# A change to a kernel

A Trainium2 kernel in raw Bass. Each change is traced through the code before it is run; then its result is given, and at the end why.

## The inputs

From the reference program:

~~~python
kernel_name = 'mk_cond_resid_d1_seqx_r4_8c6c49'
_drawn_inputs = setup_inputs
def setup_inputs(seed: int=0):
    np.random.seed(seed)
    _w = jnp.asarray
    def _rec_inputs():
        import jax
        import jax.numpy as jnp
        _rk = jax.random.key(seed)
        x = -0.0002928 + 1 * jax.random.normal(jax.random.fold_in(_rk, 1), (64, 64, 256), jnp.float32)
        _lenS = 64 - jax.random.randint(jax.random.fold_in(_rk, 7), (64,), 0, max(1, 64 // 4) + 1, jnp.int32)
        _lenS2 = 64 - jax.random.randint(jax.random.fold_in(_rk, 8), (64,), 0, max(1, 64 // 4) + 1, jnp.int32)
        cond_256 = -0.106481 + 1.03144 * jax.random.normal(jax.random.fold_in(_rk, 11), (64, 64), jnp.float32)
        return (x, cond_256)
    x, cond_256 = _rec_inputs()
    def _L0_cond_setup():
        import jax, jax.numpy as jnp
        import numpy as np
        TOP_K = 2
        EPS = 1e-06
        B, S, H, G, E, M = (2, 512, 256, 64, 8, 512)
        key = jax.random.key(seed)
        ks = jax.random.split(key, 16)
        s_h = 1.0 / np.sqrt(H)
        s_g = 1.0 / np.sqrt(G)
        s_m = 1.0 / np.sqrt(M)
        return {'x': jax.random.normal(ks[0], (B, S, H), jnp.float32), 'genre_embed': jax.random.normal(ks[1], (B, 1, G), jnp.float32), 'rms_w': jnp.ones((H,), jnp.float32), 'wg_W': jax.random.normal(ks[2], (H, E), jnp.float32) * s_h, 'wg_b': jnp.zeros((E,), jnp.float32), 'gg_W': jax.random.normal(ks[3], (G, E), jnp.float32) * s_g, 'gg_b': jnp.zeros((E,), jnp.float32), 'W1': jax.random.normal(ks[4], (E, H, M), jnp.float32) * s_h, 'b1': jnp.zeros((E, M), jnp.float32), 'W2': jax.random.normal(ks[5], (E, M, M), jnp.float32) * s_m, 'b2': jnp.zeros((E, M), jnp.float32), 'W3': jax.random.normal(ks[6], (E, M, H), jnp.float32) * s_m, 'b3': jnp.zeros((E, H), jnp.float32)}
    _L0_cond_all = _L0_cond_setup()
    _L0_cond_in = {k: v for k, v in _L0_cond_all.items() if k in ('rms_w', 'wg_W', 'wg_b', 'gg_W', 'gg_b', 'W1', 'b1', 'W2', 'b2', 'W3', 'b3')}
    del _L0_cond_all
    return {'x': x, 'cond_256': cond_256, 'L0_cond_rms_w': _L0_cond_in['rms_w'], 'L0_cond_wg_W': _L0_cond_in['wg_W'], 'L0_cond_wg_b': _L0_cond_in['wg_b'], 'L0_cond_gg_W': _L0_cond_in['gg_W'], 'L0_cond_gg_b': _L0_cond_in['gg_b'], 'L0_cond_W1': _L0_cond_in['W1'], 'L0_cond_b1': _L0_cond_in['b1'], 'L0_cond_W2': _L0_cond_in['W2'], 'L0_cond_b2': _L0_cond_in['b2'], 'L0_cond_W3': _L0_cond_in['W3'], 'L0_cond_b3': _L0_cond_in['b3']}
def setup_inputs(seed=0):
    import zlib
    import numpy as np
    out = dict(_drawn_inputs(seed))
    spreads = {'L0_cond_rms_w': (1.0, 0.2),
     'L0_cond_wg_b': (0.0, 0.1),
     'L0_cond_gg_b': (0.0, 0.1),
     'L0_cond_b1': (0.0, 0.32),
     'L0_cond_b2': (0.0, 0.1),
     'L0_cond_b3': (0.0, 0.1)}
    factors = {}
    for name, (base, spread) in spreads.items():
        noise = np.random.default_rng([zlib.crc32(name.encode()), seed]).standard_normal(out[name].shape)
        drawn = base * np.exp(spread * noise) if base else spread * noise
        out[name] = jnp.asarray(drawn.astype(out[name].dtype))
    for name, factor in factors.items():
        out[name] = (out[name] * factor).astype(out[name].dtype)
    return out
~~~

## The kernel

This version passes the check below. Parts that the changes do not touch are left out, as marked.

~~~python
from contextlib import ExitStack
import concourse.bass as bass
from concourse import mybir
ALU = mybir.AluOpType
ACT = mybir.ActivationFunctionType
AX = mybir.AxisListType
RED = bass.bass_isa.ReduceOp
F32 = mybir.dt.float32
F16 = mybir.dt.float16
I32 = mybir.dt.int32
U32 = mybir.dt.uint32
P = 128
E = 8
H = 256
M = 512
N = 4096
J = N // P
G = 64
KH = H // P
KM = M // P
T = 256
SUB = T // P
TILES = (2 * N - E) // T + E
COLS = TILES * SUB
MAXT = N // T
RING = 3
GROUPS = TILES // RING
assert TILES % RING == 0
CHUNK = 2048
CHUNKS = 2 * E
WE = 2 * CHUNK
W1_AT, W3_AT, W2_AT = 0, KH * M, KH * M + KM * H
STAGES = 3
PRM = 12 + H
TOP_LOG = 15
WSCALE = float(2.0 ** 14)
EPS = 1e-6
# ... lines 38 to 61 stand in the diff
QUAD = 4
Q4 = J // 4
def build_moe(nc, x, small_in, cond_in, weights, b3, out):
    with ExitStack() as ctx:
        def sb(name, shape, dt):
            return ctx.enter_context(nc.sbuf_tensor(name, shape, dt))
        def sem(name):
            return ctx.enter_context(nc.semaphore(name))
        w_hi = sb("w_hi", [P, E * WE], F16)
        w_lo = sb("w_lo", [P, E * WE], F16)
        stage = sb("stage", [P, STAGES, CHUNK], F32)
        prm = sb("prm", [P, E, PRM], F32)
        area = sb("area", [P, J * H], F32)
        ident = sb("ident", [P, P], F32)
        tab_from = sb("tab_from", [P, COLS], I32)
# ... lines 77 to 82 stand in the diff
        cprm = sb("cprm", [P, RING, PRM], F32)
        behind = sb("behind", [P, P], F16)
        ones16 = sb("ones16", [P, P], F16)
        iota_r = sb("iota_r", [P, T], F16)
        iota_c = sb("iota_c", [P, TILES], F16)
        packed = sb("packed", [P, KH + KH * E + 2 * E * KM], F32)
        rmsw = packed[:, 0:KH]
        wg_in = packed[:, KH:KH + KH * E].rearrange("p (k e) -> p k e", k=KH)
        bias_in = packed[:, KH + KH * E:].rearrange("p (e c) -> p e c", e=E)
# ... lines 92 to 99 left out
        fsq = sb("fsq", [P, E, 3], F32)
# ... lines 101 to 103 left out
        expo = sb("expo", [P, E, 5], I32)
        scale = sb("scale", [P, E, 5], F32)
        inv_scale = sb("inv_scale", [P, E, 5], F32)
        bound = sb("bound", [P, E, 2], F32)
# ... lines 108 to 111 left out
        rank = sb("rank", [P, E], F32)
        small = sb("small", [P, 7, 16], F32)
        tokv = sb("tokv", [P, J], F32)
        k_tile = sb("k_tile", [P, MAXT], F32)
        i_tile = sb("i_tile", [P, TILES], F32)
        part, whole = small[:, 0, :], small[:, 1, :]
# ... lines 118 to 125 stand in the diff
            return area[:, at[0] - cols:at[0]]
        h1_32, h2_32 = take(KM * T), take(KM * T)
        h1_hi, h1_lo, h2_hi, h2_lo = (take(KM * T // 2).bitcast(F16) for _ in range(4))
        xg = take(RING * SUB * H).rearrange("p (s u h) -> p s u h", s=RING, u=SUB)
        xt_hi, xt_lo = (take(KH * T // 2).bitcast(F16) for _ in range(2))
        y32 = take(SUB * H)
        yb = take(RING * SUB * H).rearrange("p (s u h) -> p s u h", s=RING, u=SUB)
        assert at[0] == J * H
        x_sb = area[:, :].rearrange("p (j h) -> p j h", j=J)
        at[0] = 0
        gate, cand, oh1, oh2, upto = (take(E * J) for _ in range(5))
        second = take(E * J)
        ex = take(E * J + J)
# ... lines 139 to 144 stand in the diff
        slot_f = take(2 * J)
        slot_i = take(2 * J).bitcast(I32)
        part_i = take(2 * J).bitcast(I32)
        wt = take(2 * J)
        wt_h = take(2 * J)
        code, pad, pos_f, wsum = (take(COLS).rearrange("p (u t) -> p u t", u=SUB) for _ in range(4))
        tile16, row_f = take(J).bitcast(F16), take(2 * J)
        pairs = area[:, at[0]:at[0] + 2 * E * J]
        hot_c = take(BATCH * TILES).bitcast(F16).rearrange("p (r n c) -> p r n c", r=2, n=BATCH)
        hot_r = take(BATCH * T).bitcast(F16).rearrange("p (r n c) -> p r n c", r=2, n=BATCH)
        hot_q = take(3 * BATCH * TILES).bitcast(F16).rearrange("p (r n v c) -> p r n v c", r=2, n=BATCH, v=3)
        assert at[0] <= J * H
        def unread(first, n):
            return w_hi[:, first:first + n].bitcast(mybir.dt.bfloat16)
        def chunk_scale(q, a):
            which = 2 if q % 2 else a
            return scale[:, q // 2, which:which + 1]
# ... lines 162 to 171 stand in the diff
            return ap.rearrange("p (e j) -> p j e", e=E)
        def by_half(table):
            return table[:, :].rearrange("p (t u) -> p u t", u=SUB)
        def over_j(ap):
            return ap.unsqueeze(2).to_broadcast([P, E, J])
        def over_e(ap):
            return ap.unsqueeze(1).to_broadcast([P, E, J])
        bank = [ctx.enter_context(nc.psum_tensor(f"bank{b}", [P, 512], F32)) for b in range(8)]
        ps_gate, ps_genre = [bank[6][:, h * P:(h + 1) * P] for h in range(2)], bank[7][:, 0:E]
        ps_sums, ps_whole = bank[7][:, 16:19], bank[7][:, 32:48]
        ps_behind, ps_total = bank[4][:, 0:E * J], bank[4][:, E * J:2 * E * J]
        ps_slots = bank[3][:, 0:3 * COLS].rearrange("p (u c) -> p u c", u=SUB)
        ps_h = [[bank[0], bank[1]], [bank[2], bank[3]]]
        ps_x, ps_y = bank[4], bank[5]
        s_const = sem("s_const")
# ... lines 187 to 195 stand in the diff
        s_genre = sem("s_genre")
        s_gmm = sem("s_gmm")
        s_gts = sem("s_gts")
        s_gate = sem("s_gate")
# ... lines 200 to 206 stand in the diff
        s_whole = sem("s_whole")
        s_pool = sem("s_pool")
        s_wsc = sem("s_wsc")
# ... lines 210 to 226 left out
        s_xg = [sem(f"s_xg{s}") for s in range(RING)]
# ... lines 228 to 240 left out
        s_y = sem("s_y")
        s_add = sem("s_add")
# ... lines 243 to 252 stand in the diff
            for c in range(Q4):
                js = J // Q4
                if c == 1:
                    sp.dma_start(packed[:, :], small_in).then_inc(s_small, 16)
# ... lines 257 to 276 stand in the diff
            def link(ins):
                chain[0] += 1
                ins.then_inc(s_pool, 1)
                pool.wait_ge(s_pool, chain[0])
# ... lines 281 to 284 left out
            pool.memset(ones16[:, :], 1.0).then_inc(s_const, 1)
# ... lines 286 to 297 left out
            def power_of_two(to, exponent, square):
                link(pool.tensor_scalar(exponent, square.bitcast(I32), -0.5 * 2.0 ** -MANT, 1.5 * BIAS,
                                        ALU.mult, ALU.add))
                return pool.tensor_scalar(to.bitcast(I32), exponent, float(TOP_LOG), 2.0 ** MANT, ALU.add, ALU.mult)
            def inverse(to, exponent):
                return pool.tensor_scalar(to.bitcast(I32), exponent, -2.0 ** MANT,
                                          (2.0 * BIAS - TOP_LOG) * 2.0 ** MANT, ALU.mult, ALU.add)
            pool.iota(tokv[:, :], pattern=[[1, J]], base=-N // 2, channel_multiplier=J,
                      allow_small_or_imprecise_dtypes=True).then_inc(s_const, 1)
            pool.iota(k_tile[:, :], pattern=[[T, MAXT]], base=0, channel_multiplier=0,
# ... lines 308 to 333 stand in the diff
                pool.wait_ge(s_var, c + 1)
                js = slice(c * J // 4, (c + 1) * J // 4)
# ... lines 336 to 340 left out
            pool.tensor_scalar(xmax4, xmax_all, 4.0, None, ALU.mult)
            link(power_of_two(sx, xexpo, xmax_all))
# ... lines 343 to 349 stand in the diff
                for u in range(SUB):
                    pool.indirect_dma_start(
                        out=xg[:, s, u, :], out_offset=None, in_=x,
                        in_offset=bass.IndirectOffsetOnAxis(ap=rows[:, u:u + 1].bitcast(U32), axis=0),
                    ).then_inc(s_xg[s], 16)
            def copy_parameters(i, s):
                e = pool.value_load(etile[0:1, bass.ds(i, 1)], min_val=0, max_val=E - 1)
                pool.tensor_copy(cprm[:, s, :], prm[:, :, :].rearrange("p e c -> p (e c)")
                                 [:, bass.ds(e * PRM, PRM)]).then_inc(s_prm, 1)
# ... lines 359 to 365 left out
            def step(i, s, first=False, late=None, next2=True, next3=True):
                s2 = (s + 2) % RING
                copy_columns(cto[:, s, :], tab_to, i, s_idx)
                if next3:
                    pool.wait_ge(s_xp, i + 1)
                    copy_columns(cfrom[:, s, :], tab_from, i + 3, s_idx)
                    pool.wait_ge(s_idx, 2 * i + 2)
                    pool.sem_inc(s_own, 1)
                    gather(s, cfrom[:, s, :])
                else:
# ... lines 376 to 382 stand in the diff
                pool.sem_inc(s_own, 1)
                if not first:
                    pool.wait_ge(s_add, i * SUB * 16)
                    pool.sem_inc(s_own, 1)
                if next2:
# ... lines 388 to 394 stand in the diff
                    copy_parameters(i, i)
            pool.wait_ge(s_tab, 1)
            for i in range(2):
                copy_columns(cw[:, i, :], tab_w, i, s_cw)
            pool.wait_ge(s_out0, OUT_PARTS * 16)
            for i in range(PEELED):
                step(i, i % RING, first=(i == 0), late=PARAMETERS_AT.get(i))
# ... lines 402 to 407 left out
            pool.wait_ge(s_add, TILES * SUB * 16)
        @block.scalar
        def _(act):
# ... lines 411 to 417 left out
            def link(ins):
                chain[0] += 1
                ins.then_inc(s_act, 1)
                act.wait_ge(s_act, chain[0])
            def squares(q):
# ... lines 423 to 433 stand in the diff
                    act.activation(junk, staged(q)[:, a * HALF:(a + 1) * HALF], ACT.Square,
                                   accum_out=wsq[:, q // 2, 2 * (q % 2) + a:2 * (q % 2) + a + 1]).then_inc(s_wsq, 1)
            def weight_scales(e):
                act.wait_ge(s_sum, e + 1)
                if e == 0:
                    act.activation(whole, ps_whole, ACT.Copy).then_inc(s_whole, 1)
                act.activation(fsq[:, e, :], ps_sums, ACT.Copy)
                link(act.activation(expo[:, e, 0:3], ps_sums.bitcast(I32), ACT.Identity,
                                    scale=-0.5 * 2.0 ** -MANT, bias=act_bias[:, 0:1]))
                link(act.activation(scale[:, e, 0:3].bitcast(I32), expo[:, e, 0:3], ACT.Identity,
                                    scale=2.0 ** MANT, bias=act_bias[:, 1:2]))
                act.sem_inc(s_wsc, 1)
            def high_parts(q):
                for a in range(2):
                    half = staged(q)[:, a * HALF:(a + 1) * HALF]
                    ins = act.activation(w_hi[:, q * CHUNK + a * HALF:q * CHUNK + (a + 1) * HALF], half, ACT.Copy,
                                         scale=chunk_scale(q, a))
# ... lines 451 to 470 stand in the diff
            def activate(i, slot, layer):
                if layer == 0:
                    act.wait_ge(s_prm, i + 1)
                done, signal, to = ((s_l1, s_h1f, h1_32), (s_l2, s_h2f, h2_32))[layer]
                for b in range(2):
                    act.wait_ge(done, 2 * i + b + 1)
                    for a in range(2):
                        m = 2 * b + a
                        act.activation(to[:, m * T:(m + 1) * T], ps_h[layer][b][:, a * T:(a + 1) * T], ACT.Relu,
                                       bias=cprm[:, slot, 4 + 4 * layer + m:5 + 4 * layer + m],
                                       scale=cprm[:, slot, layer:layer + 1]).then_inc(signal, 1)
            def weigh(i, slot):
                act.wait_ge(s_y32, i + 2)
                act.wait_ge(s_cw, i + 1)
# ... lines 485 to 504 stand in the diff
            act.sem_inc(s_y, 1)
            x_high(0)
# ... lines 507 to 513 stand in the diff
            for s in range(RING):
                i = TILES - RING + s
                step(i, s, next1=i + 1 < TILES, next2=i + 2 < TILES)
        @block.vector
        def _(dve):
            chain = [0]
            def link(ins):
                chain[0] += 1
                ins.then_inc(s_dve, 1)
                dve.wait_ge(s_dve, chain[0])
            def low_parts(q):
                for a in range(2):
                    at_w = q * CHUNK + a * HALF
                    dve.wait_ge(s_whi, 2 * q + a + 1)
                    dve.scalar_tensor_tensor(
# ... lines 529 to 535 stand in the diff
            dve.wait_ge(s_const, 8)
            link(dve.tensor_scalar(tokv[P // 2:P, :], tokv[P // 2:P, :], 1.0, None, ALU.add))
            for k in range(2):
                dve.tensor_copy(values[:, k * J:(k + 1) * J, 0], tokv[:, :])
            def small_inputs():
                dve.wait_ge(s_small, 2 * 16)
                for k in range(KH):
                    for q in range(QUAD):
# ... lines 544 to 550 stand in the diff
                link(dve.tensor_reduce(part.rearrange("p (l e) -> p l e", l=2), bsq, AX.X, ALU.add))
                dve.tensor_scalar(part[:, 0:E], part[:, 0:E], 4.0, None, ALU.mult)
                link(dve.tensor_scalar(part[:, E:], part[:, E:], 2.0, None, ALU.mult))
            def variances(c):
                js = slice(c * J // 4, (c + 1) * J // 4)
                dve.wait_ge(s_ssq, (c + 1) * J // 4)
                dve.tensor_scalar(var[:, js], ssq[:, js], 1.0 / H, EPS, ALU.mult, ALU.add).then_inc(s_var, 1)
# ... lines 558 to 563 left out
            def gates_out(h):
                dve.wait_ge(s_gmm, KH * QUAD * (h + 1))
                dve.tensor_copy(gates_t[:, h, :], bank[4 + h][:, 0:P]).then_inc(s_gts, 1)
            for jq in range(Q4):
                for k in range(KH):
                    u = KH * jq + k
                    dve.wait_ge(s_xtp, u + 1)
                    if u >= XT:
                        dve.wait_ge(s_gmm, u - XT + 1)
                    dve.tensor_copy(xT[:, u % XT, :], bank[u % 4][:, :]).then_inc(s_xts, 1)
# ... lines 574 to 582 left out
                if jq == VARIANCES_AT[-1]:
                    dve.tensor_reduce(xmax, ssq[:, :], AX.X, ALU.max).then_inc(s_norm, 1)
# ... lines 585 to 604 left out
            dve.tensor_tensor(cand_ex[:, 0:E * J].rearrange("p (e j) -> p e j", e=E), ej(gate), over_e(m1),
                              ALU.subtract)
            dve.tensor_tensor(cand_ex[:, E * J:], m2, m1, ALU.subtract).then_inc(s_diff, 1)
            dve.tensor_tensor(sel16, oh1, oh2, ALU.add).then_inc(s_sel, 1)
            dve.wait_ge(s_cnt, 1)
            link(dve.tensor_tensor_scan(upto, restart[:, :], ps_total, 0.0, ALU.mult, ALU.add))
            count = ej(upto)[:, :, J - 1:J]
            link(dve.tensor_tensor(cmp_n.rearrange("p (e k) -> p e k", e=E), count.to_broadcast([P, E, MAXT]),
# ... lines 613 to 623 stand in the diff
            link(dve.tensor_reduce(slot_f.rearrange("p (k j) -> p k j", k=2),
                                   pairs.rearrange("p (k e j) -> p k j e", k=2, e=E), AX.X, ALU.add))
            link(dve.tensor_copy(slot_i, slot_f))
            dve.tensor_scalar(part_i, slot_i, T - 1, None, ALU.bitwise_and)
            link(dve.tensor_scalar(slot_i, slot_i, T.bit_length() - 1, None, ALU.logical_shift_right))
# ... lines 629 to 638 left out
            for b in range(2 * J // BATCH):
# ... lines 640 to 642 left out
                for n in range(BATCH):
                    at_n = b * BATCH + n
                    dve.tensor_scalar(hot_r[:, b % 2, n, :], iota_r[:, :], row_f[:, at_n:at_n + 1], None, ALU.is_equal)
                link(dve.tensor_tensor(hot_c[:, b % 2], iota_c[:, :].unsqueeze(1).to_broadcast([P, BATCH, TILES]),
                                       tile16[:, ns].unsqueeze(2).to_broadcast([P, BATCH, TILES]), ALU.is_equal))
                ins = dve.tensor_tensor(hot_q[:, b % 2],
                                        hot_c[:, b % 2].unsqueeze(2).to_broadcast([P, BATCH, 3, TILES]),
                                        values[:, ns, :].unsqueeze(3).to_broadcast([P, BATCH, 3, TILES]), ALU.mult)
# ... lines 651 to 657 stand in the diff
            inv = ps_slots.rearrange("p u (v t) -> p u v t", v=3)
            link(dve.tensor_scalar(pos_f, inv[:, :, 0, :], 0.0, None, ALU.is_gt))
            link(dve.scalar_tensor_tensor(code, inv[:, :, 0, :], float(N // 2), pos_f, ALU.add, ALU.subtract))
            link(dve.tensor_copy(by_half(tab_from), code))
            dve.sem_inc(s_from, 1)
            for q in range(2):
                low_parts(q)
            def tables():
# ... lines 666 to 669 left out
                dve.tensor_scalar(by_half(tab_w), wsum, 1.0 / WSCALE, None, ALU.mult).then_inc(s_tab, 1)
            def x_low(i):
                dve.wait_ge(s_xhi, i + 1)
                dve.scalar_tensor_tensor(xt_lo, ps_x[:, :], sx, xt_hi, ALU.mult, ALU.subtract).then_inc(s_xs, 1)
            def split(i, layer):
                full, half_done, signal = ((s_h1f, s_h1h, s_h1), (s_h2f, s_h2h, s_h2))[layer]
                h, hi, lo = ((h1_32, h1_hi, h1_lo), (h2_32, h2_hi, h2_lo))[layer]
                for b in range(2):
                    cols = slice(b * 2 * T, (b + 1) * 2 * T)
                    dve.wait_ge(full, 4 * i + 2 * b + 2)
                    dve.tensor_copy(hi[:, cols], h[:, cols]).then_inc(half_done, 1)
                    dve.wait_ge(half_done, 2 * i + b + 1)
                    dve.tensor_tensor(lo[:, cols], h[:, cols], hi[:, cols], ALU.subtract).then_inc(signal, 1)
            def finish(i, slot):
                dve.wait_ge(s_l3, i + 1)
                dve.wait_ge(s_y, 2 * i + 1)
                dve.scalar_tensor_tensor(
# ... lines 687 to 713 stand in the diff
            for s in range(RING):
                i = TILES - RING + s
# ... lines 716 to 724 stand in the diff
                    u = KH * jq + k
                    if u >= 4:
                        pe.wait_ge(s_xts, u - 3)
                    for d in range(4):
                        ins = nc.tensor.transpose(bank[u % 4][:, d * P:(d + 1) * P],
                                                  x_sb[:, 4 * jq + d, k * P:(k + 1) * P], ident[:, :])
                    ins.then_inc(s_xtp, 1)
            def gates(jq):
                q = jq % QUAD
                for k in range(KH):
# ... lines 735 to 741 left out
                    ins.then_inc(s_gmm, 1)
# ... lines 743 to 745 left out
            def weight_sums(e):
                pe.wait_ge(s_wsq, 4 * (e + 1))
                if e == 0:
                    pe.wait_ge(s_norm, 1)
                    nc.tensor.matmul(ps_whole, ones32[:, :], part, start=True, stop=True)
                else:
                    pe.wait_ge(s_wsc, e)
                nc.tensor.matmul(ps_sums, ones32[:, :], wsq[:, e, 0:3], start=True, stop=False)
# ... lines 754 to 760 stand in the diff
            nc.tensor.matmul(ps_genre, cond_s, ggw_s, start=True, stop=True).then_inc(s_genre, 1)
            for jq in range(1, Q4):
                transposes(jq)
                gates(jq - 1)
                if jq == QUAD + 1:
# ... lines 766 to 777 stand in the diff
                    for u in range(SUB):
                        ins = nc.tensor.matmul(ps_slots[:, u, :], hot_r[:, b % 2, n, u * P:(u + 1) * P],
                                               hot_q[:, b % 2, n].rearrange("p v c -> p (v c)"),
# ... lines 781 to 788 stand in the diff
                    pe.wait_ge(s_xs, i)
                for k in range(KH):
                    for u in range(SUB):
                        ins = nc.tensor.transpose(ps_x[:, k * T + u * P:k * T + (u + 1) * P],
# ... lines 793 to 796 left out
            def layer(w, first, chunks, parts, banks, signal):
                hi, lo = parts
                for m in range(KM):
                    for k in range(chunks):
                        at_w = first + k * M + m * P
                        cols = slice(k * T, (k + 1) * T)
                        for n, (wp, xp) in enumerate(((w_hi, hi), (w_hi, lo), (w_lo, hi))):
                            ins = nc.tensor.matmul(
                                banks[m // 2][:, (m % 2) * T:(m % 2 + 1) * T], wp[:, bass.ds(w + at_w, P)],
                                xp[:, cols], start=(k == 0 and n == 0), stop=(k == chunks - 1 and n == 2))
                    if m % 2:
# ... lines 808 to 814 stand in the diff
                pe.wait_ge(s_h1, 2 * i + 2)
                layer(w, W2_AT, KM, (h1_hi, h1_lo), ps_h[1], s_l2)
            def layer3(i, w):
                pe.wait_ge(s_h2, 2 * i + 2)
                pe.wait_ge(s_y32, i + 1)
                for u in range(SUB):
                    for k in range(KM):
# ... lines 822 to 828 left out
            def step(i, s, turn, sums=None, next1=True, next2=True):
                w = weights_at(i)
                layer2(i, w)
                if sums is not None:
                    weight_sums(sums)
                if next1:
                    layer1(i + 1, weights_at(i + 1))
# ... lines 836 to 843 stand in the diff
            for i in range(PEELED):
                step(i, i % RING, i // RING, sums=SUMS_AT.get(i))
            wait_lows(pe, CHUNKS - 1)
            with pe.Fori(PEELED // RING, GROUPS - 1, 1) as g:
                for s in range(RING):
                    step(g * RING + s, s, g)
            for s in range(RING):
                i = TILES - RING + s
                step(i, s, GROUPS - 1, next1=i + 1 < TILES, next2=i + 2 < TILES)
def kernel(x, cond_256, L0_cond_rms_w, L0_cond_wg_W, L0_cond_wg_b, L0_cond_gg_W, L0_cond_gg_b,
# ... lines 854 to 866 left out
    packed = np.concatenate([
# ... lines 868 to 884 left out
~~~

## The check

Each version is built for the chip and then run in the instruction-level simulator with its race detector on. The run must end, and the outputs must be finite and agree with the reference within bounds. A version can fail by a data race, a semaphore race, a deadlock, NaN or inf, wrong values, a read of memory that it has not written, or a refusal by the build. The simulator fills memory that was never written with NaN and refuses most reads of bytes that still belong to an earlier tile. The race detector takes semaphore waits and drains, with what follows from them, as order. Queue order serves between TensorE's matmuls and transposes, except in the row-tile case below; on another engine it does not order a compute instruction's write after an earlier compute instruction's read, whatever the distance. It also counts as data races, when nothing orders them, two engines on one PSUM bank and 32-partition quadrant, reads included; two matmuls from different row tiles of one tiling mode into one bank and quadrant; and two Pool instructions in which different Q7 cores both read or both write the same 16 partitions, the cores being counted from each operand's start partition. A wait on an engine's compute instruction covers its earlier compute instructions. Most reads of SBUF or PSUM bytes last written under another tensor's name are refused, padding included.

## Change 1, to the kernel above

~~~diff
--- before.py
+++ after.py
@@ -38,24 +38,27 @@
 FAR = 1 << 20
 BATCH = 8
 HALF = CHUNK // 2
-PEELED = 3 * RING
-EARLY = 5
-SQUARED = 12
-GUEST = {3: ("lo", 2), 4: ("lo", 3), 5: ("lo", 4), 6: ("lo", 5), 7: ("hi", 5), 8: ("lo", 6), 9: ("hi", 6),
-         10: ("lo", 7), 11: ("hi", 7)}
-RINGED = {0: (0, 1, None), 1: (1, 1, None), 2: (2, 1, None), 12: (0, 2, 0), 13: (1, 2, 1), 14: (2, 2, 2),
-          15: (0, 3, 12)}
-BEHIND = {5: 7, 6: 9, 7: 11}
-LOWS_AT = {0: (4, 5), 1: (6, 7), 2: (8, 9), 3: (10, 11, 12), 4: (13,), 5: (14, 15)}
-SQUARES_AT = {0: (12, 13), 1: (14,), 4: (15,)}
-HIGHS_AT = {2: 5, 3: 6, 5: 7}
-SUMS_AT = {2: 6, 5: 7}
-PARAMETERS_AT = {1: 5, 4: 6, 5: 7}
-assert max(LOWS_AT) < PEELED and sorted(GUEST | RINGED) == list(range(CHUNKS))
-assert all(2 * e + 1 in sum((LOWS_AT[i] for i in LOWS_AT if i <= e - 2), ()) for e in range(2, E))
-SUMS_AFTER_BATCH = {1: 2, 4: 3, 7: 4}
+PEELED = 7 * RING
+T_FIRST = 2 * N // T // E
+FRONT = 2
+PACE = 3
+PLACES = 6
+PLACE = [0 if q == CHUNKS - 1 else q % PLACES for q in range(CHUNKS)]
+BEFORE = [max([p for p in range(q) if PLACE[p] == PLACE[q]], default=None) for q in range(CHUNKS)]
+LOWS_AT, SQUARES_AT, SUMS_AT, HIGHS_AT, PARAMETERS_AT = {0: 2, 1: 3}, {}, {}, {}, {}
+for rank in range(FRONT, E):
+    begin = PACE * (rank - FRONT)
+    SQUARES_AT.update({begin: 2 * rank, begin + 1: 2 * rank + 1})
+    SUMS_AT[begin + 2] = rank
+    HIGHS_AT.update({begin + 2: 2 * rank, begin + 3: 2 * rank + 1})
+    LOWS_AT.update({begin + 3: 2 * rank, begin + 4: 2 * rank + 1})
+    PARAMETERS_AT[begin + 3] = rank
+    assert begin + 4 <= T_FIRST * rank - 2
+assert max(LOWS_AT) < PEELED
+SUMS_BEHIND_BATCH = 4
 OUT_PARTS = 8
 WARM_START = 24
+WARM_TILES = 56
 BIAS, MANT = 127, 23
 VARIANCES_AT = (1, 2, 3, 4)
 XT = 4
@@ -77,6 +80,7 @@
         tab_to = sb("tab_to", [P, COLS], I32)
         tab_w = sb("tab_w", [P, COLS], F32)
         etile = sb("etile", [P, TILES], I32)
+        order = sb("order", [P, E], I32)
         cfrom = sb("cfrom", [P, RING, SUB], I32)
         cto = sb("cto", [P, RING, SUB], I32)
         cw = sb("cw", [P, RING, SUB], F32)
@@ -118,8 +122,8 @@
         xmax, xmax_all = small[:, 2, 0:1], small[:, 3, 0:1]
         xmax4, xexpo = small[:, 3, 1:2], small[:, 4, 2:3].bitcast(I32)
         sx, inv_sx = small[:, 4, 0:1], small[:, 4, 1:2]
-        ntile, tend = small[:, 5, 0:E], small[:, 5, E:2 * E]
-        ones8, genre = small[:, 6, 0:E], small[:, 6, E:2 * E]
+        ntile, first_slot = small[:, 5, 0:E], small[:, 5, E:2 * E]
+        tile_end, genre = small[:, 6, 0:E], small[:, 6, E:2 * E]
         at = [0]
         def take(cols):
             at[0] += cols
@@ -139,6 +143,8 @@
         sel16 = take(E * J // 2).bitcast(F16)
         cmp_n = take(E * MAXT)
         cmp_t = take(TILES * E)
+        above, at_rank, weighed = (take(E * E).rearrange("p (a b) -> p a b", a=E) for _ in range(3))
+        key, rank_of, order_f = (take(E) for _ in range(3))
         et_f = take(TILES)
         cand_ex = take(E * J + J)
         m1, m2, r1, rs = (take(J) for _ in range(4))
@@ -162,10 +168,11 @@
         xT = w_hi[:, E * WE - XT * 4 * 2 * P:].bitcast(F32).rearrange("p (r c) -> p r c", r=XT)
         gates_t = w_lo[:, 0:4 * P].bitcast(F32).rearrange("p (h c) -> p h c", h=2)
         def staged(q):
-            if q in GUEST:
-                part, e = GUEST[q]
-                return (w_hi if part == "hi" else w_lo)[:, e * WE:(e + 1) * WE].bitcast(F32)
-            return stage[:, RINGED[q][0], :]
+            place = PLACE[q]
+            if place < STAGES:
+                return stage[:, place, :]
+            part, e = ((w_lo, 7), (w_hi, 7), (w_lo, 6))[place - STAGES]
+            return part[:, e * WE:(e + 1) * WE].bitcast(F32)
         def ej(ap):
             return ap.rearrange("p (e j) -> p e j", e=E)
         def je(ap):
@@ -187,9 +194,9 @@
         s_cid = sem("s_cid")
         s_small = sem("s_small")
         s_x = [sem(f"s_x{c}") for c in range(Q4)]
-        s_w = [sem(f"s_w{c}") for c in range(STAGES)]
+        s_w = [sem(f"s_w{c}") for c in range(PLACES)]
         s_out0 = sem("s_out0")
-        s_b3 = sem("s_b3")
+        s_b3 = [sem(f"s_b3{e}") for e in range(E)]
         s_wgs = sem("s_wgs")
         s_xtp = sem("s_xtp")
         s_xts = sem("s_xts")
@@ -200,7 +207,7 @@
         s_ssq = sem("s_ssq")
         s_var = sem("s_var")
         s_pow = sem("s_pow")
-        s_guest = [sem(f"s_guest{q}") for q in GUEST]
+        s_order = sem("s_order")
         s_wsq = sem("s_wsq")
         s_sum = sem("s_sum")
         s_act = sem("s_act")
@@ -243,10 +250,7 @@
         def wait_lows(engine, q):
             engine.wait_ge(s_low, 2 * (q + 1))
         def wait_staged(engine, q):
-            if q in GUEST:
-                engine.wait_ge(s_guest[q - STAGES], 16)
-            else:
-                engine.wait_ge(s_w[RINGED[q][0]], 16 * RINGED[q][1])
+            engine.wait_ge(s_w[PLACE[q]], 16 * PLACE[:q + 1].count(PLACE[q]))
         block = ctx.enter_context(nc.Block())
         @block.sync
         def _(sp):
@@ -257,20 +261,20 @@
                 sp.dma_start(area[:, c * js * H:(c + 1) * js * H],
                              x.rearrange("(p j) h -> p (j h)", p=P)[:, c * js * H:(c + 1) * js * H])\
                   .then_inc(s_x[c], 16)
-            for q in range(CHUNKS):
-                if q in GUEST:
-                    if q == 11:
-                        sp.wait_ge(s_gmm, KH * Q4)
-                    sp.dma_start(staged(q), weights[q]).then_inc(s_guest[q - STAGES], 16)
-                else:
-                    if RINGED[q][2] is not None:
-                        wait_lows(sp, RINGED[q][2])
-                    sp.dma_start(staged(q), weights[q]).then_inc(s_w[RINGED[q][0]], 16)
-                if q == SQUARED - 1:
-                    sp.dma_start(prm[:, :, 12:PRM], b3.unsqueeze(0).to_broadcast([P, E, H])).then_inc(s_b3, 16)
-                    for n in range(OUT_PARTS):
-                        rows = slice(n * N // OUT_PARTS, (n + 1) * N // OUT_PARTS)
-                        sp.dma_start(out[rows, :], x[rows, :]).then_inc(s_out0, 16)
+            for n in range(OUT_PARTS):
+                rows = slice(n * N // OUT_PARTS, (n + 1) * N // OUT_PARTS)
+                sp.dma_start(out[rows, :], x[rows, :]).then_inc(s_out0, 16)
+            sp.wait_ge(s_order, 1)
+            for e in range(E):
+                label = sp.value_load(order[0:1, e:e + 1], min_val=0, max_val=E - 1)
+                for q in (2 * e, 2 * e + 1):
+                    if q == PLACES:
+                        sp.wait_ge(s_xg[1], SUB * 16)
+                    if BEFORE[q] is not None:
+                        wait_lows(sp, BEFORE[q])
+                    sp.dma_start(staged(q), weights[bass.ds(label * 2 + q % 2, 1), :, :].rearrange("c p f -> (c p) f"))\
+                      .then_inc(s_w[PLACE[q]], 16)
+                sp.dma_start(prm[:, e, 12:PRM], b3[bass.ds(label, 1), :].to_broadcast([P, H])).then_inc(s_b3[e], 16)
         @block.gpsimd
         def _(pool):
             chain = [0]
@@ -308,26 +312,28 @@
                       allow_small_or_imprecise_dtypes=True).then_inc(s_const, 1)
             pool.iota(i_tile[:, :], pattern=[[1, TILES]], base=0, channel_multiplier=0,
                       allow_small_or_imprecise_dtypes=True).then_inc(s_const, 1)
-            def parameters(first, n):
-                es = slice(first, first + n)
-                one, two = bound[:, es, 0], bound[:, es, 1]
-                w1_sq, w2_sq = fsq[:, es, 0], fsq[:, es, 2]
-                pool.wait_ge(s_wsc, first + n)
+            def parameters(e):
+                label = pool.value_load(order[0:1, e:e + 1], min_val=0, max_val=E - 1)
+                one, two = bound[:, e, 0:1], bound[:, e, 1:2]
+                w1_sq, w2_sq = fsq[:, e, 0:1], fsq[:, e, 2:3]
+                pool.wait_ge(s_wsc, e + 1)
+                pool.wait_ge(s_b3[e], 16)
                 link(pool.tensor_scalar(one, w1_sq, xmax4, None, ALU.mult))
-                link(pool.tensor_tensor(one, one, whole[:, es], ALU.add))
+                link(pool.tensor_tensor(one, one, whole[:, bass.ds(label, 1)], ALU.add))
                 link(pool.tensor_tensor(two, one, w2_sq, ALU.mult))
-                link(pool.tensor_tensor(two, two, whole[:, E + first:E + first + n], ALU.add))
-                link(power_of_two(scale[:, es, 3:5], expo[:, es, 3:5], bound[:, es, :]))
-                link(inverse(inv_scale[:, es, :], expo[:, es, :]))
-                c1, c2, c3 = (prm[:, es, c] for c in range(3))
-                s1, s3, s2, sh1, sh2 = (scale[:, es, c] for c in range(5))
-                inv_s1, inv_s3, inv_s2, inv_sh1, inv_sh2 = (inv_scale[:, es, c] for c in range(5))
+                link(pool.tensor_tensor(two, two, whole[:, bass.ds(label + E, 1)], ALU.add))
+                link(power_of_two(scale[:, e, 3:5], expo[:, e, 3:5], bound[:, e, :]))
+                link(inverse(inv_scale[:, e, :], expo[:, e, :]))
+                c1, c2, c3 = (prm[:, e, c:c + 1] for c in range(3))
+                s1, s3, s2, sh1, sh2 = (scale[:, e, c:c + 1] for c in range(5))
+                inv_s1, inv_s3, inv_s2, inv_sh1, inv_sh2 = (inv_scale[:, e, c:c + 1] for c in range(5))
                 pool.tensor_scalar(c1, sh1, inv_sx, None, ALU.mult)
                 pool.tensor_tensor(c2, sh2, inv_sh1, ALU.mult)
                 pool.tensor_tensor(c3, inv_sh2, inv_s3, ALU.mult)
-                for at, sh in ((4, sh1), (8, sh2)):
-                    bias = prm[:, es, at:at + 4]
-                    link(pool.tensor_tensor(bias, bias, sh.unsqueeze(2).to_broadcast([P, n, 4]), ALU.mult))
+                for at, sh in ((0, sh1), (KM, sh2)):
+                    link(pool.tensor_tensor(prm[:, e, 4 + at:4 + at + KM],
+                                            packed[:, bass.ds(label * (2 * KM) + (KH + KH * E + at), KM)],
+                                            sh.to_broadcast([P, KM]), ALU.mult))
                 pool.tensor_tensor(c1, c1, inv_s1, ALU.mult)
                 return pool.tensor_tensor(c2, c2, inv_s2, ALU.mult)
             def inverse_rms(c):
@@ -343,7 +349,9 @@
             link(inverse(inv_sx, xexpo))
             pool.memset(prm[:, :, 3:4], 0.0).then_inc(s_sx, 1)
             pool.wait_ge(s_whole, 1)
-            link(parameters(0, EARLY))
+            pool.wait_ge(s_order, 1)
+            for e in range(FRONT):
+                link(parameters(e))
             def copy_columns(to, table, i, signal):
                 pool.tensor_copy(to, table[:, bass.ds(i * SUB, SUB)]).then_inc(signal, 1)
             def gather(s, rows):
@@ -376,7 +384,7 @@
                     last = TILES - RING
                     pool.wait_ge(s_idx, 2 * last + (i - last) + 1)
                 if late is not None:
-                    link(parameters(late, 1))
+                    link(parameters(late))
                 if next2:
                     copy_parameters(i + 2, s2)
                 pool.wait_ge(s_y, 2 * i + 3)
@@ -388,7 +396,6 @@
                     copy_columns(cw[:, s2, :], tab_w, i + 2, s_cw)
                 add_rows(i, s)
             pool.wait_ge(s_from, 1)
-            pool.wait_ge(s_b3, 16)
             for i in range(RING):
                 gather(i, tab_from[:, i * SUB:(i + 1) * SUB])
                 if i < 2:
@@ -423,11 +430,8 @@
                 wait_staged(act, q)
                 for a in range(2):
                     n = 2 * q + a
-                    if q < 2 * EARLY:
+                    if q < 2 * FRONT:
                         junk = unread(n * HALF, HALF)
-                    elif q < SQUARED:
-                        act.wait_ge(s_wsq, n - 3)
-                        junk = unread((n - 4) * HALF, HALF)
                     else:
                         act.wait_ge(s_wsq, n)
                         junk = unread_late[:, :]
@@ -451,20 +455,14 @@
                     ins.then_inc(s_whi, 1)
             act.wait_ge(s_const, 8)
             act.wait_ge(s_ssq, J)
-            for q in range(4):
-                squares(q)
             act.wait_ge(s_diff, 1)
             act.activation(ex, cand_ex, ACT.Exp).then_inc(s_exp, 1)
-            for e in range(EARLY):
+            for q in range(2 * FRONT):
+                squares(q)
+            for e in range(FRONT):
                 weight_scales(e)
-                if e == EARLY - 1:
-                    act.wait_ge(s_wsq, 2 * SQUARED)
                 high_parts(2 * e)
                 high_parts(2 * e + 1)
-                if 2 * e + 4 < SQUARED:
-                    squares(2 * e + 4)
-                    squares(2 * e + 5)
-            weight_scales(EARLY)
             def x_high(i):
                 act.wait_ge(s_xp, i + 1)
                 act.activation(xt_hi, ps_x[:, :], ACT.Copy, scale=sx).then_inc(s_xhi, 1)
@@ -485,20 +483,20 @@
                 for u in range(SUB):
                     act.activation(yb[:, slot, u, :], y32[:, u * H:(u + 1) * H], ACT.Copy,
                                    scale=cw[:, slot, u:u + 1]).then_inc(s_y, 1)
-            def step(i, s, squared=(), late=None, next1=True, next2=True):
+            def step(i, s, squared=None, high=None, next1=True, next2=True):
                 activate(i, s, 1)
                 if next1:
                     activate(i + 1, (s + 1) % RING, 0)
                 if next2:
                     x_high(i + 2)
-                for q in squared:
-                    squares(q)
-                if late is not None:
-                    if late > EARLY:
-                        weight_scales(late)
-                    wait_lows(act, BEHIND[late])
-                    high_parts(2 * late)
-                    high_parts(2 * late + 1)
+                if high is not None:
+                    if high % 2 == 0:
+                        weight_scales(high // 2)
+                    if high // 2 == E - 1:
+                        wait_lows(act, 10)
+                    high_parts(high)
+                if squared is not None:
+                    squares(squared)
                 weigh(i, s)
             act.wait_ge(s_from, 1)
             act.wait_ge(s_sx, 1)
@@ -507,7 +505,7 @@
             activate(0, 0, 0)
             x_high(1)
             for i in range(PEELED):
-                step(i, i % RING, squared=SQUARES_AT.get(i, ()), late=HIGHS_AT.get(i))
+                step(i, i % RING, squared=SQUARES_AT.get(i), high=HIGHS_AT.get(i))
             with act.Fori(PEELED // RING, GROUPS - 1, 1) as g:
                 for s in range(RING):
                     step(g * RING + s, s)
@@ -529,7 +527,6 @@
                         w_lo[:, at_w:at_w + HALF], staged(q)[:, a * HALF:(a + 1) * HALF],
                         chunk_scale(q, a), w_hi[:, at_w:at_w + HALF], ALU.mult, ALU.subtract)\
                         .then_inc(s_low, 1)
-            dve.memset(ones8, 1.0)
             link(dve.memset(wgs[:, :, :, :], 0.0))
             link(dve.memset(restart[:, :], 1.0))
             link(dve.memset(ej(restart[:, :])[:, :, 0:1], 0.0))
@@ -544,7 +541,6 @@
                         ins = dve.tensor_scalar(wgs[:, k, q, q * E:(q + 1) * E], wg_in[:, k, :], rmsw[:, k:k + 1],
                                                 None, ALU.mult)
                 ins.then_inc(s_wgs, 1)
-                dve.tensor_copy(prm[:, :, 4:12], bias_in)
                 bsq = bias_sq[:, 0:64].rearrange("p (l e c) -> p l e c", l=2, e=E)
                 link(dve.tensor_tensor(bsq, bias_in.rearrange("p e (l c) -> p l e c", l=2),
                                        bias_in.rearrange("p e (l c) -> p l e c", l=2), ALU.mult))
@@ -613,11 +609,21 @@
                                    k_tile[:, :].unsqueeze(1).to_broadcast([P, E, MAXT]), ALU.is_gt))
             link(dve.tensor_reduce(ntile, cmp_n.rearrange("p (e k) -> p e k", e=E), AX.X, ALU.add))
             link(dve.tensor_scalar(ntile, ntile, 1.0, None, ALU.max))
-            link(dve.tensor_tensor_scan(tend, ones8, ntile, 0.0, ALU.mult, ALU.add))
-            link(dve.tensor_tensor(ntile, tend, ntile, ALU.subtract))
-            link(dve.tensor_scalar(ntile, ntile, float(T), None, ALU.mult))
+            link(dve.scalar_tensor_tensor(key, ntile, float(E), rank[:, :], ALU.mult, ALU.add))
+            link(dve.tensor_tensor(above, key.unsqueeze(1).to_broadcast([P, E, E]),
+                                   key.unsqueeze(2).to_broadcast([P, E, E]), ALU.is_gt))
+            dve.tensor_tensor(weighed, above, ntile.unsqueeze(1).to_broadcast([P, E, E]), ALU.mult)
+            link(dve.tensor_reduce(rank_of, above, AX.X, ALU.add))
+            dve.tensor_tensor(at_rank, rank_of.unsqueeze(1).to_broadcast([P, E, E]),
+                              i_tile[:, 0:E].unsqueeze(2).to_broadcast([P, E, E]), ALU.is_equal)
+            link(dve.tensor_reduce(first_slot, weighed, AX.X, ALU.add))
+            link(dve.tensor_tensor(at_rank, at_rank, i_tile[:, 0:E].unsqueeze(1).to_broadcast([P, E, E]), ALU.mult))
+            dve.tensor_tensor(tile_end, first_slot, ntile, ALU.add)
+            link(dve.tensor_reduce(order_f, at_rank, AX.X, ALU.add))
+            dve.tensor_copy(order[:, :], order_f).then_inc(s_order, 1)
+            link(dve.tensor_scalar(first_slot, first_slot, float(T), None, ALU.mult))
             link(dve.tensor_tensor(upto, upto, ps_behind, ALU.add))
-            link(dve.tensor_tensor(ej(upto), ej(upto), over_j(ntile), ALU.add))
+            link(dve.tensor_tensor(ej(upto), ej(upto), over_j(first_slot), ALU.add))
             both = area[:, 2 * E * J:4 * E * J].rearrange("p (k c) -> p k c", k=2)
             link(dve.tensor_tensor(pairs.rearrange("p (k c) -> p k c", k=2), both,
                                    upto.unsqueeze(1).to_broadcast([P, 2, E * J]), ALU.mult))
@@ -651,7 +657,7 @@
                 ins.then_inc(s_hot, 1)
             link(dve.tensor_tensor(cmp_t.rearrange("p (i e) -> p i e", e=E),
                                    i_tile[:, :].unsqueeze(2).to_broadcast([P, TILES, E]),
-                                   tend.unsqueeze(1).to_broadcast([P, TILES, E]), ALU.is_ge))
+                                   tile_end.unsqueeze(1).to_broadcast([P, TILES, E]), ALU.is_ge))
             link(dve.tensor_reduce(et_f, cmp_t.rearrange("p (i e) -> p i e", e=E), AX.X, ALU.add))
             link(dve.tensor_scalar(etile[:, :], et_f, float(E - 1), None, ALU.min))
             dve.wait_ge(s_inv, 2 * J // BATCH)
@@ -687,27 +693,23 @@
                     y32.rearrange("p (u h) -> p u h", u=SUB), ps_y[:, :].rearrange("p (u h) -> p u h", u=SUB),
                     cprm[:, slot, 2:3], cprm[:, slot, 12:PRM].unsqueeze(1).to_broadcast([P, SUB, H]),
                     ALU.mult, ALU.add).then_inc(s_y32, 1)
-            def step(i, s, late=(), next1=True, next2=True):
+            def step(i, s, late=None, next1=True, next2=True):
                 split(i, 1)
                 if next1:
                     split(i + 1, 0)
                 if next2:
                     x_low(i + 2)
-                for q in late[:1]:
-                    low_parts(q)
+                if late is not None:
+                    low_parts(late)
                 finish(i, s)
-                for q in late[1:]:
-                    low_parts(q)
             dve.wait_ge(s_sx, 1)
             dve.sem_inc(s_y32, 1)
             x_low(0)
             tables()
-            low_parts(2)
             split(0, 0)
             x_low(1)
-            low_parts(3)
             for i in range(PEELED):
-                step(i, i % RING, late=LOWS_AT.get(i, ()))
+                step(i, i % RING, late=LOWS_AT.get(i))
             with dve.Fori(PEELED // RING, GROUPS - 1, 1) as g:
                 for s in range(RING):
                     step(g * RING + s, s)
@@ -716,9 +718,9 @@
                 step(i, s, next1=i + 1 < TILES, next2=i + 2 < TILES)
         @block.tensor
         def _(pe):
-            def keep_busy(n, operand):
+            def keep_busy(n, operand, unused):
                 for _ in range(n):
-                    nc.tensor.matmul(bank[7][:, 0:operand.shape[-1]], operand[:, 0:P], operand, start=True, stop=True)
+                    nc.tensor.matmul(unused[:, 0:operand.shape[-1]], operand[:, 0:P], operand, start=True, stop=True)
             def transposes(jq):
                 pe.wait_ge(s_x[jq], 16)
                 for k in range(KH):
@@ -754,7 +756,7 @@
                 nc.tensor.matmul(ps_sums[:, 2:3], ones32[:, :], wsq[:, e, 3:4], start=False, stop=True)\
                   .then_inc(s_sum, 1)
             pe.wait_ge(s_const, 1)
-            keep_busy(WARM_START, ones16[:, :])
+            keep_busy(WARM_START, ones16[:, :], bank[7])
             pe.wait_ge(s_cid, 1)
             transposes(0)
             pe.wait_ge(s_wgs, 1)
@@ -766,12 +768,10 @@
                     gates_back(0)
             gates(Q4 - 1)
             gates_back(1).then_inc(s_gate, 1)
-            weight_sums(0)
             pe.wait_ge(s_const, 8)
             pe.wait_ge(s_sel, 1)
             nc.tensor.matmul(ps_behind, behind[:, :], sel16, start=True, stop=True)
             nc.tensor.matmul(ps_total, ones16[:, :], sel16, start=True, stop=True).then_inc(s_cnt, 1)
-            weight_sums(1)
             for b in range(2 * J // BATCH):
                 pe.wait_ge(s_hot, b + 1)
                 for n in range(BATCH):
@@ -781,8 +781,9 @@
                                                start=(b == 0 and n == 0 and u == 0),
                                                stop=(b == 2 * J // BATCH - 1 and n == BATCH - 1 and u == SUB - 1))
                 ins.then_inc(s_inv, 1)
-                if b in SUMS_AFTER_BATCH:
-                    weight_sums(SUMS_AFTER_BATCH[b])
+                if b == SUMS_BEHIND_BATCH:
+                    for e in range(FRONT):
+                        weight_sums(e)
             def transpose_x(i, slot, turn):
                 pe.wait_ge(s_xg[slot], turn * SUB * 16)
                 if not (isinstance(i, int) and i == 0):
@@ -808,7 +809,7 @@
                         ins.then_inc(signal, 1)
             def layer1(i, w):
                 if isinstance(i, int):
-                    wait_lows(pe, 2 * min(i, E - 1) + 1)
+                    wait_lows(pe, 2 * min(i // T_FIRST, E - 1) + 1)
                 pe.wait_ge(s_xs, i + 1)
                 layer(w, W1_AT, KH, (xt_hi, xt_lo), ps_h[0], s_l1)
             def layer2(i, w):
@@ -836,8 +837,8 @@
                 if next2:
                     transpose_x(i + 2, (s + 2) % RING, turn + (s + 2) // RING + 1)
                 layer3(i, w)
-            weight_sums(5)
             pe.wait_ge(s_from, 1)
+            keep_busy(WARM_TILES, ones16[:, :], bank[6])
             transpose_x(0, 0, 1)
             layer1(0, weights_at(0))
             transpose_x(1, 1, 1)
~~~

### Trace

1. The hunks, in order.
- Constants: `PEELED` 9→21, `T_FIRST`, `FRONT`, `PLACES`, `PLACE`/`BEFORE`, and new step schedules.
- New SBUF `order`; `first_slot`/`tile_end` in `small`; `above`, `at_rank`, `weighed`, `key`, `rank_of`, `order_f` in `area`.
- `staged`: 3 stage slots plus w_lo 7, w_hi 7, w_lo 6.
- Semaphores: `s_w`×6, `s_b3`×8, `s_order`; `s_guest` goes.
- SP: weights and b3 fetched by label, after `s_order`.
- Pool: `parameters(e)` per rank, biases from `packed`.
- ACT: two experts up front, `squares`/`high_parts` spread over steps.
- DVE: a sort by tile count, one `low_parts` per step.
- PE: `weight_sums` moved, `wait_lows` by `i // T_FIRST`, and warming on bank 6.

2. Constants. TILES = 8184//256 + 8 = 39, GROUPS = 13, MAXT = 16, T_FIRST = 4. Peeled tiles are 0..20, the loops run g = 7..11, and the last three are 36..38. LOWS_AT is {0:2, 1:3, 3:4, 4:5, 6:6, 7:7, ..., 15:12, 16:13, 18:14, 19:15}. Highs are {2:4, 3:5, 5:6, ..., 17:14, 18:15}; sums are {2:2, 5:3, ..., 17:7}. The assertion for rank 2 is 4 ≤ 6, and for rank 7 it is 19 ≤ 26.

3. Does the sort give the right permutation? `above[a,b]` is key[b] > key[a], so `rank_of[a]` counts larger keys and rank 0 has most tiles. `first_slot[a]` sums ntile over larger keys. `at_rank[r,b]` is rank_of[b] == r, times b, summed to the label. `etile` counts ends ≤ i, which gives a rank. `rank` breaks ties; its fill is left out, but it is an existing E-wide table. The permutation is right if its values are distinct and small.

4. Is the sort ordered on DVE? The Trainium skill's Vector engine page says the drain does not make a same-engine read after write safe. `weighed` has no link, but the following linked `rank_of` reduction covers it. `at_rank` is unlinked and covered by the linked `first_slot` reduction. `tile_end` reads `first_slot`, and the linked `order_f` comes before the in-place multiplication by T. `order` carries `s_order` itself. Every edge is present.

5. Is tile i always of rank ≤ i//4? Tile counts sum to at least 32 over eight experts, and they are descending, so the r largest sum to at least 4r. Tile 4 needs at most rank 1, lows 3, done by DVE in step 1; PE asks in step 3. Tile 8 needs lows 5, done in step 4. Tile 21 needs lows 11, done in step 13. After the peeled part all 16 are awaited.

6. Space in `area`: the fields reach 1824 after `ex`, 1952, 2080, 2392 after `cmp_t`, 2608 after the new ones, 2647, 2935, 3063, 3383 after `wt_h`, 3695 after `wsum`, 3759, then 4071, 6119 and 7055, under 8192. Does the shift expose `tables()`? `wsum` now lies at 3617..3695, inside h2_lo (3584..4096). `split(0, 1)` writes that only after PE's layer 2, which waited for `s_h1` from a DVE instruction behind `tables()`. Closed.

7. Staging. Place 0 holds chunks 0, 6, 12, 15; place 1 holds 1, 7, 13; place 2 holds 2, 8, 14; w_lo 7 holds 3, 9; w_hi 7 holds 4, 10; w_lo 6 holds 5, 11. Each refill waits lows of `BEFORE[q]`, and lows follow `s_whi`, hence ACT's reads. Counts for place 0 are 16, 32, 48, 64, and each DMA starts after the previous count was awaited, so no two in flight share a semaphore. The DMA page of the Trainium skill warns of exactly that sharing; it does not occur.

8. Do final weights overwrite guests? `high_parts(14)` writes w_hi 7, which held chunk 10: `wait_lows(act, 10)` stands before it. `low_parts(12)` writes w_lo 6, which held chunk 11, read by DVE itself in step 13. Between stand `dve.wait_ge(half_done, ...)` waits in steps 14 and 15 on later DVE instructions, which cover that read. `low_parts(14)` over chunk 9 closes likewise. xT lies in w_hi 7 as well: chunk 4 starts after `s_order`, behind DVE's `s_cnt` wait, behind the PE gates. Closed.

9. ACT front. Squares 0..3 write junk w_hi[0:8192]; `weight_scales(0)` links before `high_parts(0)` overwrites it. Later squares wait for `s_wsq` ≥ n, first 8, and 8 increments exist. `unread_late` is defined in left-out lines; it already served chunks 12..15.

10. Can the front deadlock? DVE gives `s_order` before the hot batches; SP loads; ACT has passed `s_diff`; PE stops at batch 4 for `s_wsq` ≥ 4, then `s_wsc` ≥ 1. DVE waits for `s_inv`, PE resumes. Nothing here waits for `s_from`. Pool's first two parameters need b3[0] and b3[1], issued before SP's `q == PLACES` wait. `s_xg[1]` ≥ 32 is met by the first slot-1 gather alone, since its successor waits for PE's use of it.

11. Steps. Step 2: PE `weight_sums(2)` needs `s_wsq` ≥ 12, squares 4 and 5 of steps 0 and 1. ACT's `weight_scales(2)` then needs `s_sum` ≥ 3. Middle: chunk 10 needs low 4 (step 3), and its squares run in step 9. Last: chunk 15 needs low 12 (step 15), squares in step 16, sum 7 in step 17, highs 17 and 18, parameters 7 in step 18. b3[7] comes after chunk 15. All waits point backwards.

12. Parameters. `packed` has 82 columns; label 7 with at = 4 reads 78..82, the end. Its load is covered through `s_order`, behind DVE's `s_small`. `whole` is by label, `fsq` and `scale` by rank, matching the weight loads. Rank r is ready at step 3(r−2)+3 or earlier, before its first copy at 4r−2.

13. Banks. Warming writes bank 6 after `s_from`; ps_gate's users lie before that DVE signal as far as printed. Moved sums write bank 7 after ACT's `s_wsc`, with groups in bank 3 unaffected.

14. Build: `weights[bass.ds(...)]` rearranges a dimension of one into 128 rows, legal if `weights` is one DRAM tensor, whose definition is left out. More unrolled `value_load`s may use more registers; no printed limit decides it.

15. No fault was found. The riskiest new access is `low_parts(12)` and `high_parts(14)` over guest chunks 11 and 10, closed by the `half_done` waits and by `wait_lows(act, 10)`. The forecast is a pass, with remaining doubt over register pressure and left-out definitions.

Verdict before the run: it passes the check (chance of passing: 77 in 100).

### Result

The version passed the check. It also gave the right result on a Trainium2 chip.

## Why change 1 passed

A near version failed with a semaphore race:

~~~text
SemaphoreRace: Pool (I-425) waits for semaphore $118 s_b3 >= 32, which can be met by SP (I-125) (incremented it to 32) and also by SP (I-153) (incremented it to 48): on hardware the wait may pass after either.
~~~

From that version to this one:

~~~diff
--- before.py
+++ after.py
@@ -197,5 +197,5 @@
         s_w = [sem(f"s_w{c}") for c in range(PLACES)]
         s_out0 = sem("s_out0")
-        s_b3 = sem("s_b3")
+        s_b3 = [sem(f"s_b3{e}") for e in range(E)]
         s_wgs = sem("s_wgs")
         s_xtp = sem("s_xtp")
@@ -275,5 +275,5 @@
                     sp.dma_start(staged(q), weights[bass.ds(label * 2 + q % 2, 1), :, :].rearrange("c p f -> (c p) f"))\
                       .then_inc(s_w[PLACE[q]], 16)
-                sp.dma_start(prm[:, e, 12:PRM], b3[bass.ds(label, 1), :].to_broadcast([P, H])).then_inc(s_b3, 16)
+                sp.dma_start(prm[:, e, 12:PRM], b3[bass.ds(label, 1), :].to_broadcast([P, H])).then_inc(s_b3[e], 16)
         @block.gpsimd
         def _(pool):
@@ -318,5 +318,5 @@
                 w1_sq, w2_sq = fsq[:, e, 0:1], fsq[:, e, 2:3]
                 pool.wait_ge(s_wsc, e + 1)
-                pool.wait_ge(s_b3, 16 * (e + 1))
+                pool.wait_ge(s_b3[e], 16)
                 link(pool.tensor_scalar(one, w1_sq, xmax4, None, ALU.mult))
                 link(pool.tensor_tensor(one, one, whole[:, bass.ds(label, 1)], ALU.add))
@@ -332,7 +332,7 @@
                 pool.tensor_tensor(c3, inv_sh2, inv_s3, ALU.mult)
                 for at, sh in ((0, sh1), (KM, sh2)):
-                    link(pool.tensor_scalar(prm[:, e, 4 + at:4 + at + KM],
+                    link(pool.tensor_tensor(prm[:, e, 4 + at:4 + at + KM],
                                             packed[:, bass.ds(label * (2 * KM) + (KH + KH * E + at), KM)],
-                                            sh, None, ALU.mult))
+                                            sh.to_broadcast([P, KM]), ALU.mult))
                 pool.tensor_tensor(c1, c1, inv_s1, ALU.mult)
                 return pool.tensor_tensor(c2, c2, inv_s2, ALU.mult)
~~~

The place most easily broken is the split of one b3 load into eight. The kernel before the change had a single b3 DMA on `s_b3`, so `pool.wait_ge(s_b3, 16)` had one meaning. Now SP issues one per rank. Between the loads for e=1 and e=2 stand only chunks 4 and 5, whose `BEFORE` is None, and the `q == PLACES` wait comes later, at chunk 6. Both b3 loads can therefore be in flight while Pool waits for rank 1.

The near version counted them all on one semaphore. Its message names exactly this: Pool waits `s_b3 >= 32`, which SP's I-125 (to 32) and I-153 (to 48) can both meet. In the near version only the b3 loads raise `s_b3`, each by 16 and in order of e, so the counts 32 and 48 belong to the loads for e=1 and e=2, and the wait is `16 * (e + 1)` at e=1.

The DMA skill page gives the rule: a DMA's increments arrive in parts, engine by engine, so a later DMA's early parts can fill an earlier count. `.then_inc(s_b3[e], 16)` with `pool.wait_ge(s_b3[e], 16)` gives each load its own count, so only that load can meet the wait. The last hunk of that diff, from `tensor_scalar` to `tensor_tensor`, touches no semaphore and has no part in the message. The weight loads also avoid the ambiguity: each place has its own `s_w`, and a refill starts only after `wait_lows(sp, BEFORE[q])`.

The trace in hindsight. The forecast was right. Step 7 came closest to the deciding rule, but applied it only to `s_w`. Steps 10 and 11 place the b3 loads for deadlock; none tests whether two of them share a count, the risk the near version shows.

Step 6 is false in its tail: "3759, then 4071, 6119 and 7055". `take(J)` and `take(2 * J)` add 96 to 3695, giving 3791, then 4103, 6151 and 7087, still under 8192.

Step 13 is too broad in "Moved sums write bank 7 after ACT's s_wsc". `weight_sums(0)` waits for `s_wsq` and `s_norm` only; `pe.wait_ge(s_wsc, e)` stands in the branch for the later ones.

Steps 3, 9, 13 and 14 leaned on left-out lines or a guess. The pass settles, for this version, the doubts over register pressure and the form of `weights`. The chip result also agrees for this version.

To carry over. When one DMA with one wait is split into several loads whose waits are separate, check for each pair whether the later's increments are ordered after the wait for the earlier's count or after the earlier's increments; if they are ordered after neither, separate semaphores, as for `s_b3` here, or a wait before the later load that gives such an order, as for `s_w`, cure it.
